# A change to a kernel

A Trainium2 kernel in raw Bass. Each change is traced through the code before it is run; then its result is given, and at the end why.

## The inputs

From the reference program:

~~~python
kernel_name = 'mk_recurrent_d1_jaxref_r8_937da6'
~~~

The reference program's inputs, by name, type and shape:

~~~text
L0_attn_x: float32 [8, 1024, 128]
L0_attn_x_proj_w: float32 [64, 128]
L0_attn_dt_proj_w: float32 [128, 32]
L0_attn_dt_proj_b: float32 [128]
L0_attn_A_log: float32 [128, 16]
L0_attn_D: float32 [128]
L0_attn_x_proj_b_w: float32 [64, 128]
L0_attn_dt_proj_b_w: float32 [128, 32]
L0_attn_dt_proj_b_b: float32 [128]
L0_attn_A_b_log: float32 [128, 16]
L0_attn_D_b: float32 [128]
L0_ffn_k0: bool [256, 512]
L0_ffn_k1: bool [512, 512]
L0_ffn_k2: bool [512, 128]
L0_ffn_s0: float32 []
L0_ffn_s1: float32 []
L0_ffn_s2: float32 []
~~~

## The kernel

This version passes the check below. Parts that the changes do not touch are left out, as marked.

~~~python
from contextlib import ExitStack
import concourse.bass as bass
from concourse import mybir
F32 = mybir.dt.float32
F32R = mybir.dt.float32r
U8 = mybir.dt.uint8
ALU = mybir.AluOpType
ACT = mybir.ActivationFunctionType
AX = mybir.AxisListType
P = 128
BANK = 512
EPS = 1e-5
EXP_AND_LN = "natural_log_exp_and_others"
LOG_SLACK = 7e-8
def after(eng, sem, count):
    if isinstance(count, int) and count <= 0:
        return
    eng.wait_ge(sem, count)
def build_scan_and_gate(nc, x, x_proj, dt_proj, dt_bias, A_log, D_skip, k0, k1, k2, scales, out):
    NB, L, D = x.shape
    S = A_log[0].shape[1]
    R = dt_proj[0].shape[1]
    F = k0.shape[1]
    SL = 4
    CH = P // SL
    SETS = S // SL
    BLOCKS = D // CH
    GROUPS = SETS * BLOCKS
    RING = 2
    D_TWICE = 2
    U_TWICE = 3
    UNITS = 2 * GROUPS
    HALVES = L // BANK
    TILES = L // P
    TH = TILES // HALVES
    FM = F // P
    QUADS = 4
    NH = 8
    NCG = 8
    GPSIMD_UNITS = (3, 7, 10, 11, 15)
    BX_AHEAD = 3
    BELOW = 1 - 2.0 ** -11
    LEAD = 9
# ... lines 44 to 48 left out
    def slot_of(twice, d, g):
        return twice * d + g if g < twice else twice + g
# ... lines 51 to 54 left out
    def by_gpsimd(b, s):
        per_batch = 2 * len(GPSIMD_UNITS)
        return per_batch * b + sum(on_gpsimd(m) for m in range(s))
    def by_vector(b, s):
        per_batch = UNITS - 2 * len(GPSIMD_UNITS)
        return per_batch * b + sum(not on_gpsimd(m) for m in range(s))
# ... lines 61 to 89 stand in the diff
        def sem(name):
            return ctx.enter_context(nc.semaphore(name))
        ident = sb("ident", [P, P])
        select = sb("select", [P, SETS, P], F32R)
        gather = sb("gather", [P, CH])
        minus_ident = sb("minus_ident", [P, P], F32R)
# ... lines 96 to 109 left out
        x_in = sb("x_in", [P, TILES, D])
        x_res = sb("x_res", [P, TILES, D])
        xnT = sb("xnT", [D, L])
# ... lines 113 to 119 left out
        rstd = sb("rstd", [P, TILES])
        shift = sb("shift", [P, TILES])
# ... lines 122 to 126 left out
        gate = sb("gate", [D, L])
        ez = sb("ez", [D, L])
        delta = sb("delta", [D, L])
        u = sb("u", [D, L])
        small, pos = delta, u
        bc = sb("bc", [P, L])
        bc_rows = nc.dram_tensor("bc_rows", [2, 2 * S, L], F32).ap()
        bc_parts = sb("bc_parts", [P, L], F32R)
        d_rep = sb("d_rep", [P, BLOCKS + D_TWICE, L])
        u_rep = sb("u_rep", [P, BLOCKS + U_TWICE, L])
# ... lines 137 to 140 left out
        first = h[:, NH - 1, :]
# ... lines 142 to 145 left out
        a_nat = second[0:BLOCKS, 0:2 * CH * S].rearrange("g (d n) -> g d n", d=2)
        third = h[:, NH - 3, :]
        a_sc = third[0:BLOCKS, 0:2 * CH * S].rearrange("g (d t p) -> g d t p", d=2, t=SETS)
        k_in = ch[:, NCG - 1, :].bitcast(U8)
        k1_in = k_in[:, 0:FM * F].rearrange("p (t n) -> p t n", n=F)
        k0_in = k_in[:, FM * F:(FM + 2) * F].rearrange("p (t n) -> p t n", n=F)
        k2_in = k_in[:, (FM + 2) * F:(FM + 2) * F + FM * D].rearrange("p (t n) -> p t n", n=D)
        decay = ctx.enter_context(nc.psum_tensor("decay", [P, HALVES, BANK], F32))
        B_rep = ctx.enter_context(nc.psum_tensor("B_rep", [P, L], F32))
        y = ctx.enter_context(nc.psum_tensor("y", [P, L], F32))
        work = [ctx.enter_context(nc.psum_tensor(f"work{n}", [P, BANK], F32)) for n in range(2)]
        proj_loaded = sem("proj_loaded")
        small_loaded = sem("small_loaded")
# ... lines 159 to 162 left out
        ident_ready = sem("ident_ready")
        select_built = sem("select_built")
        a_ordered = sem("a_ordered")
        gather_summed = sem("gather_summed")
        gather_ready = sem("gather_ready")
        minus_ready = sem("minus_ready")
        const_ready = sem("const_ready")
        dve_step = sem("dve_step")
# ... lines 171 to 173 left out
        sign_step = sem("sign_step")
        moments_ready = sem("moments_ready")
        stats_ready = sem("stats_ready")
        log_var_ready = sem("log_var_ready")
        rough_ready = sem("rough_ready")
        newton_step = sem("newton_step")
        xn_ready = sem("xn_ready")
        xnT_ready = sem("xnT_ready")
# ... lines 182 to 187 stand in the diff
        u_ready = sem("u_ready")
        bc_stored = sem("bc_stored")
        d_rep_loaded = [sem(f"d_rep_loaded{n}") for n in range(BLOCKS + D_TWICE)]
        u_rep_loaded = [sem(f"u_rep_loaded{n}") for n in range(BLOCKS + U_TWICE)]
        B_sb_loaded = sem("B_sb_loaded")
        C_rep_loaded = [sem(f"C_rep_loaded{n}") for n in range(RING)]
        bc_full = sem("bc_full")
        bc_high_ready = sem("bc_high_ready")
# ... lines 196 to 208 left out
        summed = sem("summed")
        gated_ready = sem("gated_ready")
        out_ready = sem("out_ready")
        def cols(half):
            return slice(half * BANK, (half + 1) * BANK)
# ... lines 214 to 220 stand in the diff
            if step == "net1":
                return h2_ready, FM * (HALVES * b + half) + arg + 1
            if step in ("delta", "BC", "log", "u"):
                return {"delta": z_taken, "BC": bc_ready, "log": log1p_ready, "u": u_ready}[step], \
                    HALVES * (2 * b + arg) + half + 1
            return {"turn": xnT_ready, "net2": net_out, "store": out_ready}[step], HALVES * b + half + 1
        class Section:
# ... lines 228 to 246 stand in the diff
        closing = Section(end, SETUP + len(start) + (NB - 1) * len(body))
        def bank_free(eng, sec, i, p):
            if p >= 2:
                after(eng, *taken(i, *sec.steps[p - 2]))
            elif sec is opening:
# ... lines 252 to 257 stand in the diff
            def load_x(b):
                after(sp, xnT_ready, HALVES * b)
                sp.dma_start(x_in[:], x[b].rearrange("(j p) d -> p j d", p=P)).then_inc(x_loaded, 16)
            def load_residual(b):
                after(sp, moved, 16 * (1 + HALVES) * b)
                sp.dma_start(x_res[:], x[b].rearrange("(j p) d -> p j d", p=P)).then_inc(moved, 16)
# ... lines 264 to 272 stand in the diff
            def load_delta(b, d, g):
                if g < D_TWICE:
# ... lines 275 to 281 stand in the diff
                    after(sp, u_ready, HALVES * (2 * b + d + 1))
                elif on_gpsimd(s):
# ... lines 284 to 290 stand in the diff
                after(sp, bx_gpsimd_ready, by_gpsimd(pb, s) + 1)
                spread_set(B_sb[:], d, t * SL, B_sb_loaded)
            def load_C(b, m):
                d, t, g = place(m)
                after(sp, ch_ready, UNITS * b + m - BLOCKS)
                spread_set(C_rep[:, t % RING, :], d, S + t * SL, C_rep_loaded[t % RING])
            def store(b):
                for half in range(HALVES):
                    after(sp, out_ready, HALVES * b + half + 1)
                    sp.dma_start(out[b, half * BANK:(half + 1) * BANK, :].rearrange("(j p) d -> p j d", p=P),
                                 x_res[:, half * TH:(half + 1) * TH, :]).then_inc(moved, 16)
            load_x(0)
            for d in range(2):
                sp.dma_start(xp_sb[:, d, :], x_proj[d]).then_inc(proj_loaded, 16)
                sp.dma_start(dt_sb[:, d, :], dt_proj[d]).then_inc(proj_loaded, 16)
                sp.dma_start(a_nat[:, d, :], A_log[d].rearrange("(g c) s -> g (c s)", c=CH)).then_inc(proj_loaded, 16)
            for d in range(2):
                sp.dma_start(bias_dt[:, d:d + 1], dt_bias[d].rearrange("(p a) -> p a", a=1)).then_inc(small_loaded, 16)
                sp.dma_start(skips[:, d:d + 1], D_skip[d].rearrange("(p a) -> p a", a=1)).then_inc(small_loaded, 16)
            for n in range(3):
                sp.dma_start(s_in[:, n:n + 1], scales[n].partition_broadcast(P)).then_inc(small_loaded, 16)
# ... lines 312 to 366 stand in the diff
            units(NB - 2, more=False)
            units(NB - 1, following=False)
            sp.wait_ge(moved, 16 * (1 + HALVES) * NB)
        @block.gpsimd
        def _(pool):
            pool.memset(ident[:], 0.0).then_inc(ident_zero, 1)
            pool.wait_ge(ident_zero, 1)
            pool.affine_select(out=ident[:], in_=ident[:], compare_op=ALU.not_equal, fill=1.0, base=0,
                               pattern=[[-1, P]], channel_multiplier=1).then_inc(ident_ready, 1)
# ... lines 376 to 384 left out
            def inverse(b):
                after(pool, rough_ready, b + 1)
                pool.tensor_tensor(square[:], rough[:], rough[:], ALU.mult).then_inc(newton_step, 1)
                after(pool, newton_step, 5 * b + 1)
                pool.tensor_tensor(square[:], square[:], half_var[:], ALU.mult).then_inc(newton_step, 1)
                after(pool, newton_step, 5 * b + 2)
                pool.tensor_tensor(square[:], square[:], one_and_half[:], ALU.add).then_inc(newton_step, 1)
                after(pool, newton_step, 5 * b + 3)
                pool.tensor_tensor(rstd[:], square[:], rough[:], ALU.mult).then_inc(newton_step, 1)
                after(pool, newton_step, 5 * b + 4)
                pool.tensor_tensor(shift[:], neg_mean[:], rstd[:], ALU.mult).then_inc(newton_step, 1)
# ... lines 396 to 409 left out
            def times_C(b, s, followed):
# ... lines 411 to 418 left out
                pool.tensor_tensor(ch[:, s % NCG, :], h[:, s % NH, :], C_rep[:, t % RING, :], ALU.mult)\
                    .then_inc(ch_ready, 1)
            def units(i, first, last, now=True, following=True):
                for s in range(first, last):
                    if (now and s <= UNITS) or (following and s > UNITS):
# ... lines 424 to 432 stand in the diff
                    if s == AT["softplus_1"] and following:
                        softplus(i + 1, 1)
# ... lines 435 to 441 stand in the diff
        @block.scalar
# ... lines 443 to 449 stand in the diff
                act.mul(neg_A[:], neg_A[:], -1.0).then_inc(act_step, 1)
                act.mul(s_net[:, 2:3], s_in[:, 2:3], 1.0).then_inc(act_step, 1)
                act.wait_ge(act_step, 3)
                act.wait_ge(select_built, 1 + QUADS)
                act.copy(select[:].rearrange("k t p -> k (t p)"), ch[:, 0, 0:SETS * P]).then_inc(const_ready, 1)
                act.wait_ge(const_ready, 1)
            def decay_half(b, s, k):
# ... lines 457 to 459 left out
                slot = slot_of(D_TWICE, d, g)
# ... lines 461 to 465 left out
            def evacuate(b, step, arg, half, bank, use):
# ... lines 467 to 507 left out
            def high_part(b, step, arg, half, bank):
                {"net0": high_h1, "BC": high_bc}[step](b, arg, half, bank)
            def silu(b):
                after(act, net_out, HALVES * (b + 1))
                act.activation(gate[:], gate[:], ACT.Silu, scale=s_net[:, 2:3]).then_inc(gate_ready, 1)
                act.preload_act_table_set(EXP_AND_LN)
            def rough_rstd(b):
                after(act, moments_ready, b + 1)
                act.activation(rough[:], moments[:, :, 1], ACT.Ln, bias=eps[:, 0:1]).then_inc(log_var_ready, 1)
                after(act, log_var_ready, b + 1)
                act.activation(half_var[:], moments[:, :, 1], ACT.Identity, scale=-0.5, bias=half_eps[:, 0:1])
                act.activation(neg_mean[:], moments[:, :, 0], ACT.Identity, scale=-1.0)
                act.activation(rough[:], rough[:], ACT.Exp, scale=-0.5).then_inc(rough_ready, 1)
            def normalise(b, half):
                after(act, newton_step, 5 * (b + 1))
                for j in range(half * TH, (half + 1) * TH):
                    last = act.activation(x_in[:, j, :], x_in[:, j, :], ACT.Identity, scale=rstd[:, j:j + 1],
                                          bias=shift[:, j:j + 1])
                last.then_inc(xn_ready, 1)
            def exp_of(b, d):
                phase = 2 * b + d
                after(act, z_taken, HALVES * (phase + 1))
                act.activation(ez[:], ez[:], ACT.Exp, scale=-1.0).then_inc(e_ready, 1)
                after(act, e_ready, phase + 1)
                after(act, u_ready, HALVES * phase)
                for g in range(BLOCKS):
                    after(act, d_rep_loaded[slot_of(D_TWICE, 1 - d, g)],
                          16 * SL * (times_loaded(D_TWICE, b, 0, g) if d else times_loaded(D_TWICE, b - 1, 1, g)))
                act.activation(small[:], ez[:], ACT.Identity, scale=-0.5, bias=1.0).then_inc(slope_ready, 1)
# ... lines 537 to 577 stand in the diff
        @block.vector
        def _(dve):
# ... lines 580 to 591 stand in the diff
                    last = dve.bn_stats(stats[:, j, :], x_in[:, j, :])
                last.then_inc(stats_ready, 1)
            def aggregate():
                for j in range(TILES):
                    last = dve.bn_aggr(moments[:, j, :], stats[:, j, :])
                last.then_inc(moments_ready, 1)
            def prepare_projections():
                dve.wait_ge(work_full[0], 1)
                for d in range(2):
                    src = work[0][:, d * (R + 2 * S) + R:(d + 1) * (R + 2 * S)]
                    last = dve.tensor_copy(w_bc[:, d, :].rearrange("p (n r) -> p n r", r=2 * S),
                                           src.unsqueeze(1).to_broadcast([D, QUADS, 2 * S]))
                last.then_inc(setup_taken[0], 1)
                dve.wait_ge(work_full[1], 1)
                dve.tensor_copy(a_in[:].rearrange("p d g -> p (d g)"), work[1][:, 2 * D:2 * D + 2 * GROUPS])
                dve.tensor_copy(dtT.rearrange("r d m -> r (d m)"), work[1][0:R, 0:2 * D])\
# ... lines 608 to 621 stand in the diff
                dve.tensor_scalar(w2[:], k2_in, 2.0, -1.0, ALU.mult, ALU.add).then_inc(dve_step, 1)
                dve.wait_ge(small_loaded, 16 * 7)
                dve.tensor_scalar(sign[:], s_in[:, 0:1], 0.0, 2.0, ALU.is_ge, ALU.mult).then_inc(sign_step, 1)
                dve.wait_ge(sign_step, 1)
                dve.tensor_scalar(sign[:], sign[:], -1.0, None, ALU.add).then_inc(sign_step, 1)
                dve.wait_ge(sign_step, 2)
                dve.tensor_scalar(s_net[:, 0:1], sign[:], BELOW, None, ALU.mult).then_inc(sign_step, 1)
                dve.tensor_scalar(s_net[:, 3:4], sign[:], s_in[:, 0:1], 8.0, ALU.mult, ALU.mult).then_inc(sign_step, 1)
                dve.wait_ge(sign_step, 4)
                dve.tensor_scalar(s_net[:, 1:2], s_net[:, 3:4], s_in[:, 1:2], None, ALU.mult).then_inc(sign_step, 1)
                dve.wait_ge(ident_ready, 1)
                dve.tensor_scalar(minus_sign[:], ident[:], sign[:, 0:1], -1.0, ALU.mult, ALU.mult)\
                    .then_inc(sign_step, 1)
                dve.tensor_tensor(skips[:, 2:3], skips[:, 0:1], skips[:, 1:2], ALU.add).then_inc(dve_step, 1)
# ... lines 636 to 657 stand in the diff
                dve.scalar_tensor_tensor(out=small[:, cols(half)], in0=work[bank][:], scalar=-LOG_SLACK,
                                         in1=small[:, cols(half)], op0=ALU.add, op1=ALU.max).then_inc(log1p_ready, 1)
            def delta_times_x(b, d, half, bank, use):
                after(dve, delta_ready, 2 * b + d + 1)
                after(dve, work_full[bank], use + 1)
                dve.tensor_tensor(u[:, cols(half)], work[bank][:], delta[:, cols(half)], ALU.mult).then_inc(u_ready, 1)
            def input_term(b, s):
                d, t, g = place(s)
                slot = slot_of(U_TWICE, d, g)
# ... lines 667 to 692 left out
            def gate_y(b):
# ... lines 694 to 696 left out
            def units(i, sec, first, last, now=True, following=True):
                for s in range(first, last):
# ... lines 699 to 703 left out
                    if (now and s <= UNITS) or (following and s > UNITS):
                        scan(*((i, s - 1) if s <= UNITS else (i + 1, s - 1 - UNITS)), 1)
                    if (now and s < UNITS) or (following and s >= UNITS):
                        scan(*((i, s) if s < UNITS else (i + 1, s - UNITS)), 0)
                    if s == AT["statistics"] and following:
# ... lines 709 to 738 stand in the diff
                last = pe.transpose(work[0][:, d * W:(d + 1) * W], xp_sb[:, d, :], ident[0:W, 0:W])
            last.then_inc(work_full[0], 1)
            for d in range(2):
                last = pe.transpose(work[1][0:R, d * D:(d + 1) * D], dt_sb[:, d, :], ident[:])
            for d in range(2):
                for t in range(SETS):
# ... lines 745 to 750 stand in the diff
                last = pe.matmul(work[0][:, d * D:(d + 1) * D], xp_sb[0:R, d, :], dtT[:, d, :],
                                 start=True, stop=True)
            last.then_inc(work_full[0], 1)
            def replicate_B(b, s):
                d, t, g = place(s)
                rows = slice(4 * S * d, 4 * S * (d + 1))
# ... lines 757 to 759 left out
                for half in range(HALVES):
                    last = pe.matmul(B_rep[:, cols(half)], select[rows, t, :], bc_parts[rows, cols(half)],
# ... lines 762 to 777 left out
            def background(b, step, arg, half, bank, t):
# ... lines 779 to 816 left out
                elif step == "net2":
                    if t == 0:
                        after(pe, h2_ready, FM * (HALVES * b + half + 1))
                    last = pe.matmul(dst[:], w2[:, t, :], h2[:, t, :], start=(t == 0), stop=(t == FM - 1))
                    if t < FM - 1:
                        return
                elif step == "store":
# ... lines 824 to 827 left out
                    for j in range(TH):
                        at = (half * TH + j) * P
                        last = pe.matmul(dst[:, j * P:(j + 1) * P], gate[:, at:at + P], ident[:], start=False, stop=True,
                                         skip_group_check=True)
                last.then_inc(work_full[bank], 1)
            def units(i, sec, first, last, now=True, following=True):
                for s in range(first, last):
                    if s % BLOCKS == 0 and ((now and s < UNITS) or (following and s >= UNITS)):
# ... lines 836 to 858 stand in the diff
_PAIRS = ("x_proj", "dt_proj", "dt_bias", "A_log", "D_skip")
def kernel(**inputs):
    import numpy as np
    import concourse.bacc as bacc
# ... lines 863 to 884 left out
~~~

## The check

Each version is built for the chip and then run in the instruction-level simulator with its race detector on. The run must end, and the outputs must be finite and agree with the reference within bounds. A version can fail by a data race, a semaphore race, a deadlock, NaN or inf, wrong values, a read of memory that it has not written, or a refusal by the build. The simulator fills memory that was never written with NaN and refuses most reads of bytes that still belong to an earlier tile. The race detector takes semaphore waits and drains, with what follows from them, as order. Queue order serves between TensorE's matmuls and transposes, except in the row-tile case below; on another engine it does not order a compute instruction's write after an earlier compute instruction's read, whatever the distance. It also counts as data races, when nothing orders them, two engines on one PSUM bank and 32-partition quadrant, reads included; two matmuls from different row tiles of one tiling mode into one bank and quadrant; and two Pool instructions in which different Q7 cores both read or both write the same 16 partitions, the cores being counted from each operand's start partition. A wait on an engine's compute instruction covers its earlier compute instructions. Most reads of SBUF or PSUM bytes last written under another tensor's name are refused, padding included.

## Change 1, to the kernel above

~~~diff
--- before.py
+++ after.py
@@ -61,29 +61,40 @@
     ORDER = ((0, 1, 2, 3), (1, 0, 2, 3))
     U = UNITS
     body = [
-        (0, (9, 9, 9, 9), "net1", 2, 0), (0, (10, 10, 10, 10), "net1", 3, 0), (0, (10,), "u", 1, 0),
-        (0, (10,), "u", 1, 1), (0, (11, 11, 12, 12), "net2", 0, 0),
-        (0, (13, 14), "net0", 1, 1), (0, (14, 15), "net0", 0, 1), (0, (15, 16), "net0", 2, 1), (0, (16, 17), "net0", 3, 1),
-        (1, (17,), "turn", 0, 0), (1, (17,), "turn", 0, 1), (1, (18,), "delta", 0, 0), (1, (19,), "delta", 0, 1),
-        (0, (20, 20, 20, 20), "net1", 0, 1), (0, (21, 21, 21, 21), "net1", 1, 1), (1, (21, 22), "BC", 0, 0),
-        (0, (22, 22, 22, 22), "net1", 2, 1), (1, (23,), "log", 0, 0), (1, (23,), "log", 0, 1), (1, (24, 25), "BC", 0, 1),
-        (0, (25, 25, 25, 25), "net1", 3, 1), (0, (26, 26, 27, 27), "net2", 0, 1), (1, (27,), "u", 0, 0), (1, (27,), "u", 0, 1),
-        (1, (28, 29), "net0", 0, 0), (1, (29, 30), "net0", 1, 0), (1, (30, 31), "net0", 2, 0), (1, (31, U), "net0", 3, 0),
-        (1, (U + 1,), "delta", 1, 0), (1, (U + 2,), "delta", 1, 1), (1, (U + 3, U + 4), "BC", 1, 0),
-        (1, (U + 4, U + 4, U + 4, U + 4), "net1", 0, 0), (1, (U + 5, U + 6), "BC", 1, 1),
-        (0, (U + 6,), "store", 0, 0), (0, (U + 6,), "store", 0, 1), (1, (U + 7,), "log", 1, 0),
-        (1, (U + 7,), "log", 1, 1), (1, (U + 8, U + 8, U + 8, U + 8), "net1", 1, 0)]
+        (0, (9, 9, 9, 9), (9,), "net1", 2, 0), (0, (10, 10, 10, 10), (10,), "net1", 3, 0),
+        (0, (10,), (10,), "u", 1, 0), (0, (10,), (10,), "u", 1, 1), (0, (11, 11, 12, 12), (12,), "net2", 0, 0),
+        (0, (13, 14), (13, 14), "net0", 1, 1), (0, (14, 15), (14, 15), "net0", 0, 1),
+        (0, (15, 16), (15, 16), "net0", 2, 1), (0, (16, 17), (16, 17), "net0", 3, 1),
+        (1, (17,), (17,), "turn", 0, 0), (1, (17,), (17,), "turn", 0, 1), (1, (18,), (18,), "delta", 0, 0),
+        (1, (19,), (19,), "delta", 0, 1), (0, (20, 20, 20, 20), (20,), "net1", 0, 1),
+        (0, (21, 21, 21, 21), (21,), "net1", 1, 1), (1, (21, 22), (21, 22), "BC", 0, 0),
+        (0, (22, 22, 22, 22), (22,), "net1", 2, 1), (1, (), (23, 23), "log", 0, 0), (1, (), (23, 23), "log", 0, 1),
+        (1, (24, 25), (24, 25), "BC", 0, 1), (0, (25, 25, 25, 25), (25,), "net1", 3, 1),
+        (0, (26, 26, 27, 27), (27,), "net2", 0, 1), (1, (27,), (27,), "u", 0, 0), (1, (27,), (27,), "u", 0, 1),
+        (1, (28, 29), (28, 29), "net0", 0, 0), (1, (29, 30), (29, 30), "net0", 1, 0),
+        (1, (30, 31), (30, 31), "net0", 2, 0), (1, (31, U), (31, U), "net0", 3, 0),
+        (1, (U + 1,), (U + 1,), "delta", 1, 0), (1, (U + 2,), (U + 2,), "delta", 1, 1),
+        (1, (U + 3, U + 4), (U + 3, U + 4), "BC", 1, 0), (1, (U + 4, U + 4, U + 4, U + 4), (U + 4,), "net1", 0, 0),
+        (1, (U + 5, U + 6), (U + 5, U + 6), "BC", 1, 1), (0, (U + 6,), (U + 6,), "store", 0, 0),
+        (0, (U + 6,), (U + 6,), "store", 0, 1), (1, (), (U + 7, U + 7), "log", 1, 0),
+        (1, (), (U + 7, U + 7), "log", 1, 1), (1, (U + 8, U + 8, U + 8, U + 8), (U + 8,), "net1", 1, 0)]
     AT = dict(
-        statistics=9, u_1=10, aggregate=10, rough_rstd=11, inverse=11, normalise=(13, 16),
-        exp_0=20, small_0=21, constants=24, store_bc_0=26, log1p_0=23, softplus_0=24, u_0=27, silu=28,
-        gate_y=U + 4, exp_1=U + 5, small_1=U + 6, skip_term=U + 5, softplus_1=U + 8, store_bc_1=U + 8)
-    start = [(1, {"net0": ((U, U), (U, U + 1), (U + 1, U + 1), (U + 2, U + 2))[arg],
-                  "BC": (24 + half, 24 + half) if arg == 0 else units}.get(step, units), step, arg, half)
-             for ahead, units, step, arg, half in body if ahead == 1]
-    start.sort(key=lambda part: part[1][0])
+        statistics=9, aggregate=10, rough_rstd=11, inverse=11, normalise=(13, 16), exp_0=20, small_0=21,
+        store_bc_0=26, softplus_0=24, silu=28, gate_y=U + 3, exp_1=U + 5,
+        small_1=U + 6, skip_term=U + 5, softplus_1=U + 8, store_bc_1=U + 8, load_delta_0=(26, 26, 31, U),
+        load_delta_1=(10, 10, 15, 16), load_u_0=(28, 28, 28, 29), load_u_1=(11, 11, 11, 13),
+        load_residual=14, load_x=20, store=U + 7, set_ahead=3, sum=3)
+    start = [
+        (1, (), (), "turn", 0, 0), (1, (), (), "turn", 0, 1), (1, (), (), "delta", 0, 0),
+        (1, (), (), "delta", 0, 1), (1, (), (), "BC", 0, 0), (1, (), (), "BC", 0, 1),
+        (1, (U, U), (U, U), "net0", 0, 0), (1, (U, U + 1), (U, U + 1), "net0", 1, 0),
+        (1, (U + 1, U + 1), (U + 1, U + 1), "net0", 2, 0), (1, (U + 2, U + 2), (U + 2, U + 2), "net0", 3, 0),
+        (1, (U + 1,), (U + 1,), "delta", 1, 0), (1, (U + 2,), (U + 2,), "delta", 1, 1),
+        (1, (U + 3, U + 4), (U + 3, U + 4), "BC", 1, 0), (1, (U + 4, U + 4, U + 4, U + 4), (U + 4,), "net1", 0, 0),
+        (1, (U + 5, U + 6), (U + 5, U + 6), "BC", 1, 1), (1, (), (U + 7, U + 7), "log", 1, 0),
+        (1, (), (U + 7, U + 7), "log", 1, 1), (1, (U + 8, U + 8, U + 8, U + 8), (U + 8,), "net1", 1, 0)]
     end = [step for step in body if step[0] == 0]
     SETUP = 3
-    FIRST_CONSTANTS = 27
     with ExitStack() as ctx:
         def sb(name, shape, dt=F32):
             return ctx.enter_context(nc.sbuf_tensor(name, shape, dt))
@@ -182,6 +193,7 @@
         z_taken = sem("z_taken")
         e_ready = sem("e_ready")
         slope_ready = sem("slope_ready")
+        first_log_ready = sem("first_log_ready")
         small_ready = sem("small_ready")
         log1p_ready = sem("log1p_ready")
         delta_ready = sem("delta_ready")
@@ -214,7 +226,7 @@
         def steps(s, k):
             half = k if s < GROUPS else HALVES - 1 - k
             return half, slice(half * BANK, (half + 1) * BANK)
-        def taken(i, ahead, units, step, arg, half):
+        def taken(i, ahead, units, results, step, arg, half):
             b = i + ahead
             if step == "net0":
                 return h1_lo_ready, FM * (HALVES * b + half) + ORDER[half].index(arg) + 1
@@ -228,19 +240,16 @@
             def __init__(self, steps, first, per_batch=0):
                 self.steps, self.first, self.per_batch = steps, first, per_batch
             def parts(self, unit, i):
-                for p, (ahead, units, step, arg, half) in enumerate(self.steps):
+                for p, (ahead, units, results, step, arg, half) in enumerate(self.steps):
                     for t, u in enumerate(units):
                         if u == unit:
                             yield i + ahead, step, arg, half, (self.first + p) % 2, p, t
-            def results(self, unit, i):
-                for p, (ahead, units, step, arg, half) in enumerate(self.steps):
-                    if units[-1] == unit:
-                        n = self.first + p
-                        yield p, i + ahead, step, arg, half, n % 2, n // 2 + i * (self.per_batch // 2)
-            def halfway(self, unit, i):
-                for p, (ahead, units, step, arg, half) in enumerate(self.steps):
-                    if step in ("net0", "BC") and units[0] == unit:
-                        yield p, i + ahead, step, arg, half, (self.first + p) % 2
+            def results(self, unit, i, last=True):
+                for p, (ahead, units, results, step, arg, half) in enumerate(self.steps):
+                    n = self.first + p
+                    for t, u in enumerate(results):
+                        if u == unit and (t == len(results) - 1 or not last):
+                            yield p, t, i + ahead, step, arg, half, n % 2, n // 2 + i * (self.per_batch // 2)
         assert len(body) % 2 == 0
         opening = Section(start, SETUP)
         looped = Section(body, SETUP + len(start), len(body))
@@ -252,6 +261,9 @@
                 after(eng, setup_taken[(SETUP + p) % 2], 1 + p)
             else:
                 after(eng, *taken(i - 1, *body[p - 2]))
+        def spread_block(eng, rep, source, slot, g, loaded):
+            for r in range(SL):
+                eng.dma_start(rep[r:P:SL, slot, :], source[g * CH:(g + 1) * CH, :]).then_inc(loaded[slot], 16)
         block = ctx.enter_context(nc.Block())
         @block.sync
         def _(sp):
@@ -264,9 +276,6 @@
             def store_bc(b, d):
                 after(sp, bc_ready, HALVES * (2 * b + d + 1))
                 sp.dma_start(bc_rows[d], bc[2 * S * d:2 * S * (d + 1), :]).then_inc(bc_stored, 16)
-            def spread_block(rep, source, slot, g, loaded):
-                for r in range(SL):
-                    sp.dma_start(rep[r:P:SL, slot, :], source[g * CH:(g + 1) * CH, :]).then_inc(loaded[slot], 16)
             def spread_set(rep, d, row, loaded):
                 rows = bc_rows[d, row:row + SL, :]
                 sp.dma_start(rep, rows.unsqueeze(0).to_broadcast([CH, SL, L])).then_inc(loaded, 16)
@@ -275,7 +284,7 @@
                     after(sp, delta_ready, 2 * b + d + 1)
                 else:
                     after(sp, a_ready[HALVES - 1], UNITS * b + GROUPS * d - BLOCKS + g + 1)
-                spread_block(d_rep, delta, slot_of(D_TWICE, d, g), g, d_rep_loaded)
+                spread_block(sp, d_rep, delta, slot_of(D_TWICE, d, g), g, d_rep_loaded)
             def load_u(b, d, g):
                 pb, s = (b, GROUPS - BLOCKS + g) if d else (b - 1, UNITS - BLOCKS + g)
                 if g < U_TWICE:
@@ -284,7 +293,7 @@
                     after(sp, bx_gpsimd_ready, by_gpsimd(pb, s) + 1)
                 else:
                     after(sp, bx_ready, by_vector(pb, s) + 1)
-                spread_block(u_rep, u, slot_of(U_TWICE, d, g), g, u_rep_loaded)
+                spread_block(sp, u_rep, u, slot_of(U_TWICE, d, g), g, u_rep_loaded)
             def load_B(b, m):
                 d, t, g = place(m)
                 pb, s = (b, m - 1) if m else (b - 1, UNITS - 1)
@@ -312,55 +321,49 @@
             sp.dma_start(k0_in, k0.rearrange("(t p) n -> p t n", p=P)).then_inc(nets_loaded, 16)
             sp.dma_start(k1_in, k1.rearrange("(t p) n -> p t n", p=P)).then_inc(nets_loaded, 16)
             sp.dma_start(k2_in, k2.rearrange("(t p) n -> p t n", p=P)).then_inc(nets_loaded, 16)
-            def opening_loads():
+            def first_batch():
+                store_bc(0, 0)
                 for g in range(2):
-                    after(sp, delta_ready, 1)
-                    spread_block(d_rep, delta, g, g, d_rep_loaded)
-                    after(sp, u_ready, HALVES)
-                    spread_block(u_rep, u, slot_of(U_TWICE, 0, g), g, u_rep_loaded)
-                store_bc(0, 0)
+                    load_delta(0, 0, g)
                 sp.wait_ge(bc_stored, 16)
                 spread_set(C_rep[:, 0, :], 0, S, C_rep_loaded[0])
                 spread_set(B_sb[:], 0, 0, B_sb_loaded)
-                for g in range(2, BLOCKS):
-                    spread_block(d_rep, delta, slot_of(D_TWICE, 0, g), g, d_rep_loaded)
-                    spread_block(u_rep, u, slot_of(U_TWICE, 0, g), g, u_rep_loaded)
+                spread_block(sp, d_rep, delta, slot_of(D_TWICE, 0, 2), 2, d_rep_loaded)
+                spread_block(sp, u_rep, u, slot_of(U_TWICE, 0, 3), 3, u_rep_loaded)
+                spread_block(sp, d_rep, delta, slot_of(D_TWICE, 0, 3), 3, d_rep_loaded)
                 spread_set(C_rep[:, 1, :], 0, S + SL, C_rep_loaded[1])
                 sp.wait_ge(bx_gpsimd_ready, 1)
                 spread_set(B_sb[:], 0, SL, B_sb_loaded)
             def units(i, now=True, following=True, more=True):
-                for s in range(LEAD, UNITS + LEAD):
+                for s in range(LEAD if now else UNITS, UNITS + LEAD):
                     if not now:
-                        if s == AT["u_0"] + 1:
-                            opening_loads()
-                        if s == UNITS + 2 * BLOCKS - 3:
+                        if s == UNITS + 2 * BLOCKS - AT["set_ahead"]:
                             load_C(0, 2 * BLOCKS)
                             load_B(0, 2 * BLOCKS)
                     else:
                         for d, b, ready in ((1, i, now), (0, i + 1, following)):
                             if not ready:
                                 continue
-                            first = GROUPS if d else UNITS
                             for g in range(BLOCKS):
-                                if s == ((AT["softplus_1"] + 2 - UNITS if d else AT["softplus_0"] + 2) if g < D_TWICE
-                                         else first - 3 + g):
+                                if s == AT["load_delta_1" if d else "load_delta_0"][g]:
                                     load_delta(b, d, g)
-                                if s == (AT["u_1" if d else "u_0"] + 1 if g < U_TWICE else first - 3):
+                                if s == AT["load_u_1" if d else "load_u_0"][g]:
                                     load_u(b, d, g)
-                        m = s + 3
+                        m = s + AT["set_ahead"]
                         if m % BLOCKS == 0 and (m < UNITS or following):
                             load_C(*((i, m) if m < UNITS else (i + 1, m - UNITS)))
                             load_B(*((i, m) if m < UNITS else (i + 1, m - UNITS)))
-                    if s == AT["u_1"] + 4 and now:
+                    if s == AT["load_residual"] and now:
                         load_residual(i)
-                    if s == AT["normalise"][1] + 4 and following and more:
+                    if s == AT["load_x"] and following and more:
                         load_x(i + 2)
-                    if s == AT["store_bc_0"] and following and now:
+                    if s == AT["store_bc_0"] and following:
                         store_bc(i + 1, 0)
                     if s == AT["store_bc_1"] and following:
                         store_bc(i + 1, 1)
-                    if s == UNITS + 7 and now:
+                    if s == AT["store"] and now:
                         store(i)
+            first_batch()
             units(-1, now=False)
             with sp.Fori(0, NB - 2) as i:
                 units(i)
@@ -424,9 +427,9 @@
                         times_C(*((i, s - 1) if s <= UNITS else (i + 1, s - 1 - UNITS)), s <= GROUPS or following)
                     if s == AT["inverse"] and following:
                         inverse(i + 1)
-                    if s == AT["small_0"] and following and now:
+                    if s == AT["small_0"] and following:
                         small_log1p(2 * (i + 1))
-                    if s == AT["softplus_0"] and following and now:
+                    if s == AT["softplus_0"] and following:
                         softplus(i + 1, 0)
                     if s == AT["small_1"] and following:
                         small_log1p(2 * (i + 1) + 1)
@@ -435,7 +438,8 @@
                     m = s + BX_AHEAD
                     if on_gpsimd(m) and ((now and m < UNITS) or (following and m >= UNITS)):
                         input_term(*((i, m) if m < UNITS else (i + 1, m - UNITS)))
-            units(-1, LEAD, UNITS + LEAD, now=False)
+            inverse(0)
+            units(-1, UNITS, UNITS + LEAD, now=False)
             with pool.Fori(0, NB - 1) as i:
                 units(i, LEAD, UNITS + LEAD)
             units(NB - 1, LEAD, UNITS + 1, following=False)
@@ -443,7 +447,6 @@
         def _(act):
             act.preload_act_table_set(EXP_AND_LN)
             def finish_constants():
-                act.wait_ge(sign_step, 5)
                 act.wait_ge(setup_taken[1], 1)
                 act.activation(neg_A[:], a_in[:], ACT.Exp).then_inc(act_step, 1)
                 act.wait_ge(act_step, 1)
@@ -537,41 +540,61 @@
             def log_half(phase, half, bank):
                 after(act, e_ready, phase + 1)
                 act.activation(work[bank][:], ez[:, cols(half)], ACT.Ln, bias=1.0).then_inc(work_full[bank], 1)
+            def others(i, sec, s, now, following):
+                if s == AT["silu"] and now:
+                    silu(i)
+                for p, t, b, step, arg, half, bank, use in sec.results(s, i, last=False):
+                    if step in ("net0", "BC") and t == 0:
+                        high_part(b, step, arg, half, bank)
+                    elif step == "log":
+                        if t == 0:
+                            bank_free(act, sec, i, p)
+                            log_half(2 * b + arg, half, bank)
+                    elif step != "u":
+                        evacuate(b, step, arg, half, bank, use)
+                if s == AT["rough_rstd"] and following:
+                    rough_rstd(i + 1)
+                for half in range(HALVES):
+                    if s == AT["normalise"][half] and following:
+                        normalise(i + 1, half)
+                if s == AT["exp_0"] and following:
+                    exp_of(i + 1, 0)
+                if s == AT["exp_1"] and following:
+                    exp_of(i + 1, 1)
             def units(i, sec, first, last, now=True, following=True):
                 for s in range(first, last):
                     if (now and s <= UNITS) or (following and s > UNITS):
                         decay_half(*((i, s - 1) if s <= UNITS else (i + 1, s - 1 - UNITS)), 1)
+                    others(i, sec, s - 0.5, now, following)
                     if (now and s < UNITS) or (following and s >= UNITS):
                         decay_half(*((i, s) if s < UNITS else (i + 1, s - UNITS)), 0)
-                    if s == AT["silu"] and now:
-                        silu(i)
-                    first_parts = {p: part for p, *part in sec.halfway(s, i)}
-                    for p, b, step, arg, half, bank, use in sec.results(s, i):
-                        if p in first_parts:
-                            high_part(*first_parts.pop(p))
-                        if step == "u":
-                            continue
-                        if step == "log":
-                            bank_free(act, sec, i, p)
-                            log_half(2 * b + arg, half, bank)
-                        else:
-                            evacuate(b, step, arg, half, bank, use)
-                    for part in first_parts.values():
-                        high_part(*part)
-                    if s == AT["rough_rstd"] and following:
-                        rough_rstd(i + 1)
-                        if not now:
-                            act.wait_ge(small_loaded, 16 * 7)
-                    for half in range(HALVES):
-                        if s == AT["normalise"][half] and following and now:
-                            normalise(i + 1, half)
-                    if s == AT["exp_0"] and following:
-                        exp_of(i + 1, 0)
-                    if s == AT["constants"] and not now:
-                        finish_constants()
-                    if s == AT["exp_1"] and following:
-                        exp_of(i + 1, 1)
-            units(-1, opening, LEAD, UNITS + LEAD, now=False)
+                    others(i, sec, s, now, following)
+                    if s == UNITS + 1 and not now:
+                        spread_block(act, u_rep, u, slot_of(U_TWICE, 0, 2), 2, u_rep_loaded)
+            def first_batch():
+                act.wait_ge(proj_loaded, 16 * 6)
+                for d in range(2):
+                    for t in range(SETS):
+                        last = act.copy(a_sc[:, d, t, :].rearrange("g (c s) -> g c s", s=SL),
+                                        a_nat[:, d, :].rearrange("g (c s) -> g c s", s=S)[:, :, t * SL:(t + 1) * SL])
+                last.then_inc(a_ordered, 1)
+                rough_rstd(0)
+                act.wait_ge(small_loaded, 16 * 7)
+                finish_constants()
+                for p, (ahead, units, results, step, arg, half) in enumerate(start[:2 * HALVES]):
+                    n = SETUP + p
+                    evacuate(0, step, arg, half, n % 2, n // 2)
+                exp_of(0, 0)
+                for half in range(HALVES):
+                    act.activation(gate[:, cols(half)], ez[:, cols(half)], ACT.Ln, bias=1.0).then_inc(first_log_ready, 1)
+                for half in range(HALVES):
+                    n = SETUP + 2 * HALVES + half
+                    evacuate(0, "BC", 0, half, n % 2, n // 2)
+                act.wait_ge(u_ready, HALVES)
+                for g in range(2):
+                    spread_block(act, u_rep, u, slot_of(U_TWICE, 0, g), g, u_rep_loaded)
+            first_batch()
+            units(-1, opening, UNITS, UNITS + LEAD, now=False)
             with act.Fori(0, NB - 1) as i:
                 units(i, looped, LEAD, UNITS + LEAD)
             units(NB - 1, closing, LEAD, UNITS + LEAD, following=False)
@@ -580,12 +603,17 @@
             dve.memset(half_eps[:], -0.5 * EPS)
             dve.memset(one_and_half[:], 1.5)
             dve.memset(eps[:], EPS).then_inc(dve_step, 1)
-            dve.wait_ge(proj_loaded, 16 * 6)
-            for d in range(2):
-                for t in range(SETS):
-                    last = dve.tensor_copy(a_sc[:, d, t, :].rearrange("g (c s) -> g c s", s=SL),
-                                           a_nat[:, d, :].rearrange("g (c s) -> g c s", s=S)[:, :, t * SL:(t + 1) * SL])
-            last.then_inc(a_ordered, 1)
+            def finish_selectors():
+                dve.wait_ge(ident_ready, 1)
+                dve.tensor_reduce(gather[:], ident[:].rearrange("p (c s) -> p c s", s=SL), AX.X, ALU.add)\
+                    .then_inc(gather_ready, 1)
+                ones = u[:, 0:2 * S]
+                dve.tensor_reduce(ones, ident[:].rearrange("p (n r) -> p r n", r=2 * S), AX.X, ALU.add)\
+                    .then_inc(gather_summed, 1)
+                dve.wait_ge(gather_summed, 1)
+                dve.tensor_scalar(minus_ident[:].rearrange("p (n r) -> p n r", r=2 * S),
+                                  ones.unsqueeze(1).to_broadcast([P, QUADS, 2 * S]), -1.0, None, ALU.mult)\
+                    .then_inc(minus_ready, 1)
             def statistics(b):
                 after(dve, x_loaded, 16 * (b + 1))
                 for j in range(TILES):
@@ -608,14 +636,15 @@
                     .then_inc(setup_taken[1], 1)
             def normalise_first():
                 dve.wait_ge(newton_step, 5)
-                for j in range(TILES):
-                    last = dve.tensor_scalar(x_in[:, j, :], x_in[:, j, :], rstd[:, j:j + 1], shift[:, j:j + 1],
-                                             ALU.mult, ALU.add)
-                last.then_inc(xn_ready, HALVES)
-            def finish_weights():
+                for half in range(HALVES):
+                    for j in range(half * TH, (half + 1) * TH):
+                        last = dve.tensor_scalar(x_in[:, j, :], x_in[:, j, :], rstd[:, j:j + 1], shift[:, j:j + 1],
+                                                 ALU.mult, ALU.add)
+                    last.then_inc(xn_ready, 1)
                 dve.wait_ge(work_full[0], 2)
                 dve.tensor_copy(w_delta[:].rearrange("r d m -> r (d m)"), work[0][:, 0:2 * D])\
                     .then_inc(setup_taken[0], 1)
+            def finish_weights():
                 dve.wait_ge(nets_loaded, 16 * 3)
                 dve.tensor_tensor(w0[:], k0_in[:, 0, :], k0_in[:, 1, :], ALU.subtract).then_inc(dve_step, 1)
                 dve.tensor_scalar(w1[:], k1_in, 2.0, -1.0, ALU.mult, ALU.add).then_inc(dve_step, 1)
@@ -636,22 +665,25 @@
                 dve.wait_ge(ident_ready, 1)
                 dve.wait_ge(dve_step, 5)
                 dve.tensor_scalar(skip_diag[:], ident[:], skips[:, 2:3], None, ALU.mult).then_inc(dve_step, 1)
-                dve.tensor_reduce(gather[:], ident[:].rearrange("p (c s) -> p c s", s=SL), AX.X, ALU.add)\
-                    .then_inc(gather_ready, 1)
-                ones = k0_in[:, 0, 0:8 * S].bitcast(F32)
-                dve.wait_ge(dve_step, 2)
-                dve.tensor_reduce(ones, ident[:].rearrange("p (n r) -> p r n", r=2 * S), AX.X, ALU.add)\
-                    .then_inc(gather_summed, 1)
-                dve.wait_ge(gather_summed, 1)
-                dve.tensor_scalar(minus_ident[:].rearrange("p (n r) -> p n r", r=2 * S),
-                                  ones.unsqueeze(1).to_broadcast([P, QUADS, 2 * S]), -1.0, None, ALU.mult)\
-                    .then_inc(minus_ready, 1)
             def first_softplus():
                 dve.wait_ge(slope_ready, 1)
                 dve.tensor_tensor(small[:], small[:], ez[:], ALU.mult).then_inc(small_ready, 1)
-            def last_of_first_softplus():
+                dve.wait_ge(small_ready, 1)
+                for half in range(HALVES):
+                    dve.wait_ge(first_log_ready, half + 1)
+                    dve.scalar_tensor_tensor(out=small[:, cols(half)], in0=gate[:, cols(half)], scalar=-LOG_SLACK,
+                                             in1=small[:, cols(half)], op0=ALU.add, op1=ALU.max)\
+                        .then_inc(log1p_ready, 1)
                 dve.wait_ge(log1p_ready, HALVES)
                 dve.tensor_tensor(delta[:], small[:], pos[:], ALU.add).then_inc(delta_ready, 1)
+                dve.wait_ge(delta_ready, 1)
+                dve.tensor_tensor(u[:], delta[:], xnT[:], ALU.mult).then_inc(u_ready, HALVES)
+            def first_high_bc(half):
+                bank = (SETUP + 2 * HALVES + half) % 2
+                rows = slice(0, 2 * S)
+                dve.wait_ge(bc_full, half + 1)
+                dve.tensor_copy(bc_parts[rows, cols(half)], work[bank][rows, :])
+                dve.tensor_copy(bc[rows, cols(half)], work[bank][rows, :]).then_inc(bc_high_ready, 1)
             def log1p(phase, half, bank, use):
                 after(dve, small_ready, phase + 1)
                 after(dve, work_full[bank], use + 1)
@@ -709,30 +741,37 @@
                         statistics(i + 1)
                     if s == AT["aggregate"] and following:
                         aggregate()
-                        if not now:
-                            prepare_projections()
-                    if s == AT["inverse"] and not now:
-                        normalise_first()
-                        finish_weights()
-                    if s == AT["log1p_0"] and not now:
-                        first_softplus()
-                    for p, b, step, arg, half, bank, use in sec.results(s, i):
+                    for p, t, b, step, arg, half, bank, use in sec.results(s, i):
                         if step == "log":
                             log1p(2 * b + arg, half, bank, use)
                         if step == "u":
                             delta_times_x(b, arg, half, bank, use)
-                    if s == AT["log1p_0"] and not now:
-                        last_of_first_softplus()
                     if s == AT["gate_y"] and now:
                         gate_y(i)
-            units(-1, opening, LEAD, UNITS + LEAD, now=False)
+            def first_batch():
+                finish_selectors()
+                statistics(0)
+                dve.wait_ge(stats_ready, 1)
+                aggregate()
+                prepare_projections()
+                normalise_first()
+                for half in range(HALVES):
+                    first_high_bc(half)
+                first_softplus()
+                finish_weights()
+            first_batch()
+            units(-1, opening, UNITS, UNITS + LEAD, now=False)
             with dve.Fori(0, NB - 1) as i:
                 units(i, looped, LEAD, UNITS + LEAD)
             units(NB - 1, closing, LEAD, UNITS + LEAD, following=False)
         @block.tensor
         def _(pe):
+            def keep_busy(times):
+                for _ in range(times):
+                    pe.matmul(B_rep[:, 0:P], ident[:], ident[:], start=True, stop=True)
+            pe.wait_ge(ident_ready, 1)
+            keep_busy(10)
             pe.wait_ge(proj_loaded, 16 * 6)
-            pe.wait_ge(ident_ready, 1)
             pe.wait_ge(a_ordered, 1)
             W = R + 2 * S
             for d in range(2):
@@ -745,6 +784,7 @@
                     at = 2 * D + d * GROUPS + t * BLOCKS
                     last = pe.transpose(work[1][:, at:at + BLOCKS], a_sc[:, d, t, :], ident[0:BLOCKS, 0:BLOCKS])
             last.then_inc(work_full[1], 1)
+            keep_busy(4)
             pe.wait_ge(setup_taken[0], 1)
             pe.wait_ge(setup_taken[1], 1)
             for d in range(2):
@@ -836,23 +876,31 @@
                         replicate_B(*((i, s) if s < UNITS else (i + 1, s - UNITS)))
                     if s == AT["skip_term"] and following:
                         skip_term(i + 1)
-                    if s == AT["softplus_0"] and not now:
-                        pe.wait_ge(minus_ready, 1)
-                    if s == FIRST_CONSTANTS and not now:
+                    if s == UNITS and not now:
                         pe.wait_ge(dve_step, 6)
                         pe.wait_ge(sign_step, 6)
-                        pe.wait_ge(const_ready, 1)
                         pe.wait_ge(gather_ready, 1)
                     for b, step, arg, half, bank, p, t in sec.parts(s, i):
-                        if step == "log":
-                            continue
                         if t == 0:
                             bank_free(pe, sec, i, p)
                         background(b, step, arg, half, bank, t)
-                    m = s - QUADS
+                    m = s - AT["sum"]
                     if m % QUADS == 3 and (now and m < UNITS or following and m >= UNITS):
                         sum_states(*((i, m) if m < UNITS else (i + 1, m - UNITS)))
-            units(-1, opening, LEAD, UNITS + LEAD, now=False)
+            def first_batch():
+                keep_busy(8)
+                for p, (ahead, units, results, step, arg, half) in enumerate(start[:3 * HALVES]):
+                    if step == "delta" and half == 0:
+                        keep_busy(2)
+                    bank_free(pe, opening, -1, p)
+                    background(0, step, arg, half, (SETUP + p) % 2, 0)
+                keep_busy(3)
+                pe.wait_ge(minus_ready, 1)
+                for half in range(HALVES):
+                    background(0, "BC", 0, half, (SETUP + 2 * HALVES + half) % 2, 1)
+                pe.wait_ge(const_ready, 1)
+            first_batch()
+            units(-1, opening, UNITS, UNITS + LEAD, now=False)
             with pe.Fori(0, NB - 1) as i:
                 units(i, looped, LEAD, UNITS + LEAD)
             units(NB - 1, closing, LEAD, UNITS + LEAD, following=False)
~~~

### Trace

1. Hunks in order.
   - Schedule: `body` entries gain a `results` tuple, `log` loses its PE units, `AT` gains load times and `load_x=20`, `start` becomes a literal list, `FIRST_CONSTANTS` goes.
   - Semaphores: `first_log_ready` is added.
   - `taken` and `Section`: signatures change, `halfway` goes, and `results` yields `t`.
   - `spread_block`: hoisted, with an engine argument.
   - Sync: `first_batch` replaces `opening_loads`; `units` starts at `UNITS` when `now` is false; loads are keyed by `AT`.
   - Pool: `inverse(0)` moves ahead of the opening units.
   - Scalar: `others`; `first_batch` with the `a_sc` copies, `exp_of(0, 0)`, two Ln into `gate`, and u_rep loads.
   - Vector: `finish_selectors` with `ones` in `u`, `normalise_first` per half, `first_high_bc`, the whole first softplus, `first_batch`.
   - Tensor: `keep_busy` into `B_rep`, `first_batch`, sum offset 3.

2. Sizes. `body` runs `30, 31, U`, and `ORDER` has four FM values. The `(31, U)` pair makes 32 units consistent, and `slot_of` and the `GPSIMD_UNITS` values fit GROUPS = 16, BLOCKS = 4, SETS = 4. The `start` list with `half` in 0, 1 gives HALVES = 2. LEAD is 9, so a full pass covers s = 9..40.

3. Bank counting. `start` has 6 + 4 + 2 + 1 + 1 + 1 + 2 + 1 = 18 entries, so `looped` begins at n = 21. Is the bank use still right for the first parts? Setup gives `work_full[0]` two increments and `work_full[1]` one. The first turn has n = 3, bank 1, use 1, wait 2; the second has n = 4, bank 0, use 2, wait 3. Both match the next increment. At the seam, `body[-2]` and `body[-1]` are log (1,1) and net1 (1,0), the same as the last two of `start`. The counts agree.

4. The opening on PE. `bank_free(pe, opening, -1, 0)` needs `setup_taken[1]` ≥ 1, raised in `prepare_projections`; p = 1 needs `setup_taken[0]` ≥ 2, raised at the end of `normalise_first` after `dve.wait_ge(work_full[0], 2)`. PE raises that second `work_full[0]` before `first_batch`. No cycle is visible there.

5. Scratch `ones = u[:, 0:2 * S]`. Could ScalarE's later write of `pos`, which is `u`, meet DVE's read of `ones`? The read precedes `normalise_first` on DVE, whose `then_inc(xn_ready, 1)` covers earlier DVE instructions. The transposes that feed the scalar evacuation depend on the normalised tiles; their wait lines in `background` are left out. Nothing printed points to a fault.

6. `first_high_bc`. It waits `bc_full` ≥ half + 1 and reads bank (7 + half) % 2, that is banks 1 and 0, as PE computes with `(SETUP + 2 * HALVES + half) % 2`. DVE raises `bc_high_ready` once per half in place of ScalarE, since ScalarE's `first_batch` calls only `evacuate` for BC. The accumulating pass on PE follows `pe.wait_ge(minus_ready, 1)`; its own wait on `bc_high_ready` is in left-out lines.

7. First softplus. ScalarE writes `gate` halves with `then_inc(first_log_ready, 1)` and DVE waits `half + 1`. `small` is covered by `small_ready`; `u` is written after `delta_ready` ≥ 1. `u_ready` rises by HALVES at once, and both loaders wait for it or issue after something that does: ScalarE has `act.wait_ge(u_ready, HALVES)`. On Sync the g = 3 u_rep load follows no direct `u_ready` wait in `first_batch`: `store_bc`, `load_delta`, `bc_stored`, then C and B spreads, then `spread_block(sp, u_rep, u, ..., 3, ...)`. Is `u` finished by then? `load_delta` waits `delta_ready` ≥ 1, which precedes the `u` write on DVE, and `bc_stored` depends only on `bc_ready`. No printed wait on Sync orders this read of `u` after `dve.tensor_tensor(u[:], delta[:], xnT[:], ALU.mult)`. The removed `after(sp, u_ready, HALVES)` did so before. `bc_ready` comes from ScalarE's BC evacuation, issued before ScalarE's `u_ready` wait. This is a possible unordered access, to be weighed against the following steps.

8. Can step 7 be closed by another wait? `delta_ready` is incremented by the delta instruction, and the `u` instruction itself waits on it, so `delta_ready` ≥ 1 cannot imply `u`. The DMA queue gives no such order: the Trainium skill's DMA engine page names the completion semaphore as the ordering a kernel author has. B_sb and C_rep spreads do not touch `u`. The C_rep and B_sb spreads wait for nothing from DVE after `delta_ready`. So the read of `u[96:128]` by the g = 3 load is not ordered after its write. This is a data race on a printed path, however late the load runs.

9. Steps skipped by the new Sync range. `for s in range(LEAD if now else UNITS, UNITS + LEAD)` gives s = 32..40 for i = -1. Which opening events lay below 32? `store_bc_0` at 26 is replaced in `first_batch`. `load_x` at 20, `if s == AT["load_x"] and following and more: load_x(i + 2)`, used to issue `load_x(1)` at i = -1 (16 + 4 = 20). Now no s equals 20, and `first_batch` on Sync has no `load_x`. The only other call is `load_x(0)`.

10. Follow `x_loaded`. After `load_x(0)` it holds 16. In iteration 0 of the vector loop, s = 9: `statistics(1)` does `after(dve, x_loaded, 16 * (b + 1))`, that is 32. Sync's next `load_x` is `load_x(2)` at s = 20, whose first line is `after(sp, xnT_ready, HALVES * b)`, that is 4. The first batch gives 2; the other two come from batch 1's turn at s = 17, which depends on `normalise(1)`, then `inverse(1)`, then `statistics(1)`. DVE waits for Sync and Sync for DVE. The hang is certain on every schedule.

11. Other opening work. Residual load 0 is at s = 14 with `now`, in iteration 0, so it stays. The `softplus_1` and `store_bc_1` events at 40 are in range. `load_C(0, 8)` falls at s = 37. Sum at m = s - 3 reaches m = 31 at s = 34, before `store` at U + 7 = 39.

12. Is step 7 firm? Its partition range, g = 3, is `source[96:128]` of `u`, while the DVE instruction writes all of `u`. The detector's order may still come through BC timing: the scalar BC evacuation waits `work_full`, raised by PE after `bc_high_ready`, raised by DVE's `first_high_bc`, which DVE issues before `first_softplus`. That chain ends before the `u` write, so it adds nothing. For g = 2, the `spread_block` of `delta` in the hunk likewise rests on `delta_ready` alone, correctly, as it reads `delta`.

13. Weighing. Two faults appear. The missing `load_x(1)` is a certain stop: `x_loaded` stays at 16 against a wait of 32. The Sync read of `u` without `u_ready` is met earlier in the run, in the opening. In time, however, the read sits behind `bc_stored`, a full DRAM store, and two broadcast spreads, so the values would land well; whether it is reported depends on indirect order through left-out lines, such as what `spread_set` of B and C, or `store_bc`'s `bc_ready` evacuation, is made to wait for. The BC evacuation's lines 467 to 507 are not printed and may carry a wait that orders it. The hang rests wholly on printed lines, so it is the forecast, with the race as the alternative.

Verdict before the run: it deadlocks (chance of passing: 2 in 100).

### Result

The version failed with a data race.

~~~text
RaceCondition: Single-core race (core 0)
READ(u) without proper synchronization with prior op WRITE(u) which is DVE instruction #44, but this READ is only synchronized with DVE instructions through #43. The current op is SDMA packets on HWDGE queue of SP (qSPDynamicHW) engines 0,1,2,3,4,5,6,7,8,9,10,11,12,13,14,15 (#32 on engine 0).
Prior Instruction I-1903 : DVE TensorTensor out=[dt.float32@u_set:[[1024, 128], [1, 1024]]] in=[dt.float32@delta_set:[[1024, 128], [1, 1024]], dt.float32@xnT_set:[[1024, 128], [1, 1024]]] op=AluOpType.mult  update:S[u_ready]+=2
Current Instruction I-88 :  SP DMACopy out=[dt.float32@u_rep_set+6144:[[28672, 32], [1, 1024]]] in=[dt.float32@u_set+98304:[[1024, 32], [1, 1024]]] queue=qSPDynamicHW mode=Copy oob_is_err=True cce_op=AluOpType.bypass single_packet=False ant_dge_precooked=False  update:S[u_rep_loaded6]+=16
~~~

## Trying a fix

Steps 7 and 8 found it: the read `u_set+98304` is SP's g = 3 load, `u_rep_loaded6`; DVE #44 is the write that raises `u_ready` by 2, and `delta_ready` reaches only #43. SP needs `u_ready`. Steps 9 and 10's missing `load_x(1)` is restored too.

~~~diff
--- before.py
+++ after.py
@@ -330,7 +330,9 @@
                 spread_set(B_sb[:], 0, 0, B_sb_loaded)
                 spread_block(sp, d_rep, delta, slot_of(D_TWICE, 0, 2), 2, d_rep_loaded)
+                sp.wait_ge(u_ready, HALVES)
                 spread_block(sp, u_rep, u, slot_of(U_TWICE, 0, 3), 3, u_rep_loaded)
                 spread_block(sp, d_rep, delta, slot_of(D_TWICE, 0, 3), 3, d_rep_loaded)
                 spread_set(C_rep[:, 1, :], 0, S + SL, C_rep_loaded[1])
+                load_x(1)
                 sp.wait_ge(bx_gpsimd_ready, 1)
                 spread_set(B_sb[:], 0, SL, B_sb_loaded)
~~~

The new wait puts the g = 3 read after DVE #44, which needs nothing from that load. `load_x(1)` waits for `xnT_ready` 2, reached after the first two turns, and brings `x_loaded` to 32 for `statistics(1)`; later calls keep their counts. Neither wait closes a cycle in the printed lines. The risk is another fault in left-out lines, around moved work or buffer reuse, which this early stop hid. Chance of passing: 77 in 100.

The patched version deadlocked.

~~~text
DeadlockException: Deadlock detected!
simulate(): machine quiescent with 25 timeline(s) still parked — deadlock:
  core 0 I-103: parked on SemWait { wait: SyncWait { sync_type: semaphore, id: 168, ant_name: Some("ch_ready"), wait_mode: sem_ge_imm, wait_value: Some(4), wait_reg: None }, receive_overhead_ns: 0 }
  core 0 I-1130: parked on SemWait { wait: SyncWait { sync_type: semaphore, id: 144, ant_name: Some("u_rep_loaded2"), wait_mode: sem_ge_imm, wait_value: Some(64), wait_reg: None }, receive_overhead_ns: 4 }
  core 0 I-1941: parked on SemWait { wait: SyncWait { sync_type: semaphore, id: 144, ant_name: Some("u_rep_loaded2"), wait_mode: sem_ge_imm, wait_value: Some(64), wait_reg: None }, receive_overhead_ns: 7 }
  core 0 I-1943: parked on DeviceAcquire { device: Engine { engine: DVE, component: WAIT_STAGE }, role: OTHER, parts: DeviceParts { mask: 65535, mode: 0 } }
[cut]
~~~

### A second try, on top of the first

The first race is gone; this stop was hidden behind it. The message, cut after four entries, has I-1130 and I-1941 parked on `u_rep_loaded2` at 64, and I-103 on `ch_ready` at 4. Slot 2 gets its four increments of 16 only from the `act` `spread_block` that change 1 placed under `s == UNITS + 1 and not now`. It stands after `others(i, sec, s, now, following)`, where `start` has "delta" 1, 0 due at `U + 1`. That evacuation overwrites `pos`, which is `u`, so I-1130 is likely its left-out wait for the copies of `u`: ScalarE then waits for a load it issues afterwards. I-1941 is likely a DVE consumer of slot 2. The load must come before every such wait. `first_batch` already holds `u_ready`, and no scan or evacuation of the units stands before it.

~~~diff
--- before.py
+++ after.py
@@ -572,6 +572,4 @@
                         decay_half(*((i, s) if s < UNITS else (i + 1, s - UNITS)), 0)
                     others(i, sec, s, now, following)
-                    if s == UNITS + 1 and not now:
-                        spread_block(act, u_rep, u, slot_of(U_TWICE, 0, 2), 2, u_rep_loaded)
             def first_batch():
                 act.wait_ge(proj_loaded, 16 * 6)
@@ -594,5 +592,5 @@
                     evacuate(0, "BC", 0, half, n % 2, n // 2)
                 act.wait_ge(u_ready, HALVES)
-                for g in range(2):
+                for g in range(U_TWICE):
                     spread_block(act, u_rep, u, slot_of(U_TWICE, 0, g), g, u_rep_loaded)
             first_batch()
~~~

Slots 0, 1 and 2 each receive four DMAs, so `u_rep_loaded2` reaches 64 before ScalarE enters its units, and both parked waits can pass. The loads read `u` behind `act.wait_ge(u_ready, HALVES)`, and the totals of every semaphore stay as they were. Slot 6 still comes from Sync. The run stopped in the opening units, so the seam into the loop remains untried; a third fault there is the main risk. Chance of passing: 77 in 100.

The patched version passed the check.

The pass confirms the three edits together; none was tested alone, and nothing was run on a chip. They cure the faults and give up the late issue of the slot 2 load inside unit `UNITS + 1`. "only from the `act` `spread_block`" holds for the first 64: Sync's `load_u` fills slot 2 for later batches. "reaches 64 before ScalarE enters its units" claims too much: the patch issues the four DMAs before the units, and the count reaches 64 when they complete, which may be later. That I-1130 is ScalarE's wait before writing `pos` was a guess at left-out lines.

## Why change 1 failed

The deciding rule is the check's: semaphore waits and drains make order, and a wait on an engine's compute instruction covers that instruction and its earlier compute instructions, never the next. The passing kernel ran `after(sp, u_ready, HALVES)` in `opening_loads()` before every u load.

The second fault's rule: an engine must issue a load before any wait, its own or one it depends on, that needs that load to complete. The passing kernel issued all of these loads on Sync, so they did not stand behind the waits of ScalarE's own units.

The Trainium skill's architecture page agrees that engines synchronise only through semaphores, so a chip could load stale `u` too. Whether it would in a given run was not tried.

The trace in hindsight. Step 13 went wrong. Steps 7 and 8 had found the pair and closed every printed route, yet step 13 said that "whether it is reported depends on indirect order through left-out lines". The printed waits gave no such order: the `u` write itself waits on `delta_ready`, and step 12 noted that the BC chain ends before it. The message settles the left-out lines: the read was synchronized with DVE only through #43, the instruction before the `u` write. Step 7's clause that "both loaders wait for it or issue after something that does" is false for Sync, as the rest of that step finds.

"the values would land well" fails as an argument: the detector goes by waits, not time. Nor do the spreads delay the load by any wait: between `bc_stored` and the load Sync waits for nothing, so the spreads are merely issued first.

The ranking was also reversed. The race stands in Sync's `first_batch()`, whereas the wait on `x_loaded` for 32 comes in the first loop pass. The missing `load_x(1)` follows from printed lines; its hang was never run, since the patched version restores the load.

"Two faults appear" missed a third, the late ScalarE load of slot 2. It stopped the run after the first try, which had already restored `load_x(1)`. It stands in the opening units, ahead of the loop pass in which step 10 placed its hang. Step 11 went through the opening work without placing this load against the "delta" evacuation of the same unit.

To carry over. When a change splits one queue's loads between two engines, check that on each engine the waits before a load, with what follows from them, order it after the write of the bytes it reads, and that the engine issues each load before any wait, its own or one it depends on, that needs the load to complete. Rank an access that no wait orders by where it first stands in the run, not by how late it would probably execute.
